# A change to a kernel

A Trainium2 kernel in raw Bass. Each change is traced through the code before it is run; then its result is given, and at the end why.

## The inputs

From the reference program:

~~~python
kernel_name = 'mk_adaln_ffn_d1_seqx_r4_cf9f3c'
_drawn_inputs = setup_inputs
def setup_inputs(seed: int=0):
    np.random.seed(seed)
    _w = jnp.asarray
    def _rec_inputs():
        import jax
        import jax.numpy as jnp
        _rk = jax.random.key(seed)
        x = -0.000125 + 0.9999 * jax.random.normal(jax.random.fold_in(_rk, 1), (128, 64, 256), jnp.float32)
        _lenS = 64 - jax.random.randint(jax.random.fold_in(_rk, 7), (128,), 0, max(1, 64 // 4) + 1, jnp.int32)
        _lenS2 = 64 - jax.random.randint(jax.random.fold_in(_rk, 8), (128,), 0, max(1, 64 // 4) + 1, jnp.int32)
        cond_1024 = 0.00513981 + 1.0024 * jax.random.normal(jax.random.fold_in(_rk, 11), (128, 256), jnp.float32)
        return (x, cond_1024)
    x, cond_1024 = _rec_inputs()
    def _L0_cond_setup():
        import jax, jax.numpy as jnp
        import numpy as np
        IN_FEATURES = 256
        OUT_FEATURES = 256
        BATCH = 32
        SEQ = 256
        EPS = 1e-08
        key = jax.random.key(seed)
        k1, k2, k3 = jax.random.split(key, 3)
        Efou = jax.random.normal(k1, (BATCH, SEQ, IN_FEATURES), dtype=jnp.float32)
        y = jax.random.normal(k2, (BATCH, IN_FEATURES), dtype=jnp.float32)
        weight = jax.random.normal(k3, (IN_FEATURES, OUT_FEATURES), dtype=jnp.float32)
        return {'Efou': Efou, 'y': y, 'weight': weight}
    _L0_cond_all = _L0_cond_setup()
    _L0_cond_in = {k: v for k, v in _L0_cond_all.items() if k in ('weight',)}
    del _L0_cond_all
    def _L0_ffn_setup():
        import jax, jax.numpy as jnp
        import numpy as np
        TOP_K = 2
        CAP_FACTOR = 1.25
        def _gelu(x):
            return 0.5 * x * (1.0 + jnp.tanh(jnp.sqrt(2.0 / jnp.pi) * (x + 0.044715 * x ** 3)))
        key = jax.random.key(seed)
        ks = jax.random.split(key, 6)
        B, S, D, F, E = (4, 512, 256, 1024, 8)
        return {'hidden_states': jax.random.normal(ks[0], (B, S, D), dtype=jnp.float32), 'wr': jax.random.normal(ks[1], (E, D), dtype=jnp.float32) * 0.02, 'w1': jax.random.normal(ks[2], (E, D, F), dtype=jnp.float32) * 0.02, 'b1': jnp.zeros((E, F), dtype=jnp.float32), 'w2': jax.random.normal(ks[3], (E, F, D), dtype=jnp.float32) * 0.02, 'b2': jnp.zeros((E, D), dtype=jnp.float32)}
    _L0_ffn_all = _L0_ffn_setup()
    _L0_ffn_in = {k: v for k, v in _L0_ffn_all.items() if k in ('wr', 'w1', 'b1', 'w2', 'b2')}
    del _L0_ffn_all
    return {'x': x, 'cond_1024': cond_1024, 'L0_cond_weight': _L0_cond_in['weight'], 'L0_ffn_wr': _L0_ffn_in['wr'], 'L0_ffn_w1': _L0_ffn_in['w1'], 'L0_ffn_b1': _L0_ffn_in['b1'], 'L0_ffn_w2': _L0_ffn_in['w2'], 'L0_ffn_b2': _L0_ffn_in['b2']}
def setup_inputs(seed=0):
    import zlib
    import numpy as np
    out = dict(_drawn_inputs(seed))
    spreads = {'L0_ffn_b1': (0.0, 0.305), 'L0_ffn_b2': (0.0, 0.1)}
    factors = {}
    for name, (base, spread) in spreads.items():
        noise = np.random.default_rng([zlib.crc32(name.encode()), seed]).standard_normal(out[name].shape)
        drawn = base * np.exp(spread * noise) if base else spread * noise
        out[name] = jnp.asarray(drawn.astype(out[name].dtype))
    for name, factor in factors.items():
        out[name] = (out[name] * factor).astype(out[name].dtype)
    return out
~~~

## The kernel

This version passes the check below. Parts that the changes do not touch are left out, as marked.

~~~python
from contextlib import ExitStack
import numpy as np
import concourse.bass as bass
from concourse import mybir
F32 = mybir.dt.float32
F32R = mybir.dt.float32r
BF16 = mybir.dt.bfloat16
I32 = mybir.dt.int32
ALU = mybir.AluOpType
ACT = mybir.ActivationFunctionType
AX_X = mybir.AxisListType.X
P = 128
B, S, D = 128, 64, 256
E, F, TOP_K = 8, 1024, 2
T = B * S
CAP = max(8, int(max(1, T * TOP_K // E) * 1.25))
KC = D // P
FC = F // P
EPS = 1e-8
TILES = 4
ROWS = TILES * P
GROUPS = T // ROWS
GB = ROWS // S
SUBS = 2
SLOTS = SUBS * P
BLOCKS = CAP // SLOTS
LEAST = 4
LAG = 3
TILES_E = CAP // P
COLS = E * TILES_E + SUBS
TABLE = P * COLS
RING = 4
OPEN = 2
assert CAP % SLOTS == 0 and ROWS == 512 and T % (4 * ROWS) == 0
WCOLS = KC * F
PIECE = 512
PIECES = 2 * WCOLS // PIECE
PAD = SUBS * P
NO_SLOT = float(1 << 22)
BIG = 3.0e38
def build(nc, x, cond, w, wr_t, w1, b1_t, w2, b2, ident, tri, expert_low, slot_base, token_ids,
          plan_consts, empty_table, out):
    hidden = nc.dram_tensor("hidden", [T + PAD, D], F32, kind="Internal").ap()
    table = nc.dram_tensor("table", [TABLE, 2], I32, kind="Internal").ap()
    x_rows = x.rearrange("b s d -> (b s) d").rearrange("(g j p) d -> g p j d", j=TILES, p=P)
    out_rows = out[0:T, :].rearrange("(g j p) d -> g p j d", j=TILES, p=P)
    hidden_rows = hidden[0:T, :].rearrange("(g j p) d -> g p j d", j=TILES, p=P)
    table_rows = table.rearrange("(p c) v -> p c v", p=P)
    w1_rows = w1.rearrange("e (k p) f -> e p k f", p=P)
    w2_rows = w2.rearrange("e (c p) d -> e p c d", p=P)
    with ExitStack() as ctx:
        def sb(name, shape, dt=F32):
            return ctx.enter_context(nc.sbuf_tensor("sb_" + name, shape, dt))
        def sem(name):
            return ctx.enter_context(nc.semaphore(name))
        bank = [ctx.enter_context(nc.psum_tensor(f"bank{i}", [P, 512], F32)) for i in range(8)]
# ... lines 57 to 60 left out
        low_sb = sb("expert_low", [P, E])
        base_sb = sb("slot_base", [P, E])
        ids_sb = sb("ids", [P, T // P], I32)
        cond_sb = sb("cond", [P, D])
        w_sb = sb("w", [P, KC, D])
        wsq_sb = sb("wsq", [P, KC, D])
        wr_sb = sb("wr", [P, KC, E])
        b1_sb = sb("b1", [P, E * FC])
        b2_sb = sb("b2", [P, E * D])
        warm_sb = sb("warm", [P, 1])
        b1_now = [sb(f"b1_now{u}", [P, FC]) for u in range(2)]
        zero_sb = sb("zero", [P, D])
        plan_sb = sb("plan_consts", [P, BLOCKS + (E + 1) * E])
        steps_e = sb("steps_e", [P, E, BLOCKS])
        count_e = sb("count_e", [P, E + 1])
        sums_e = sb("sums_e", [P, E + 1, E])
# ... lines 77 to 89 left out
        RE = [P, TILES, E]
# ... lines 91 to 97 left out
        before = sb("before", [P, E], BF16)
# ... lines 99 to 123 left out
        XT = KC * SLOTS
        xt_hi = sb("xt_hi", [P, XT], F32R)
        xt_lo = sb("xt_lo", [P, XT], F32R)
        h_raw = [sb(f"h_raw{i}", [P, SLOTS]) for i in range(RING)]
        h_hi = [sb(f"h_hi{i}", [P, SLOTS], F32R) for i in range(RING)]
        h_lo = [sb(f"h_lo{i}", [P, SLOTS], F32R) for i in range(RING)]
        y_sb = [sb(f"y{s}", [P, D]) for s in range(SUBS)]
        first_in = sem("first_in")
# ... lines 132 to 158 left out
        pay_ready = sem("pay_ready")
        pool_paced = sem("pool_paced")
        sp_paced = sem("sp_paced")
        bias_now = sem("bias_now")
        totals_done = sem("totals_done")
        plan_step = sem("plan_step")
        plan_ready = sem("plan_ready")
        first_loaded = sem("first_loaded")
        filled_ready = sem("filled_ready")
        table_loaded = sem("table_loaded")
        gather_listed = sem("gather_listed")
        add_listed = sem("add_listed")
        gathered_first = sem("gathered_first")
        gathered_third = sem("gathered_third")
        gathered = sem("gathered")
        w_hi_done = sem("w_hi_done")
        w_lo_done = sem("w_lo_done")
        xt_hi_done = sem("xt_hi_done")
        xt_ready = sem("xt_ready")
        xt_used = sem("xt_used")
        h_open = sem("h_open")
        gelu_done = sem("gelu_done")
        h_ready = sem("h_ready")
        y_done = sem("y_done")
        y_biased = sem("y_biased")
        y_ready = sem("y_ready")
        CONSTS = 5
        SPLIT_AT = (2, 3, 4, 5)
        assert PIECES == 2 * len(SPLIT_AT) and LEAST > LAG == 3 and BLOCKS < 16
        y_bank = [bank[2], bank[3]]
        h_bank = bank[4:8]
        out_filled = 16 * (SUBS + GROUPS)
        PEEL = 4
        FILLING = GROUPS - 3
        def plan_of(eng, e):
            both = eng.value_load(plan[0:1, bass.ds(e, 1)], min_val=0)
            before = both // 16
            return before, before + both % 16 + LEAST
        def all_blocks(eng, less=0):
            at = less * (E + 1) + E
            return eng.value_load(plan[0:1, at:at + 1], min_val=16 * (E * LEAST - less * LAG)) // 16
        block = ctx.enter_context(nc.Block())
        @block.sync
        def _(sp):
            sp.dma_start(cond_sb[:, :], cond).then_inc(first_in, 16)
            sp.dma_start(ident_sb[:, :], ident).then_inc(first_in, 16)
# ... lines 205 to 208 left out
            for s in range(SUBS):
                rows = slice(T + s * P, T + (s + 1) * P)
                sp.dma_start(hidden[rows, :], zero_sb[:, :]).then_inc(pad_zero, 16)
                sp.dma_start(out[rows, :], zero_sb[:, :]).then_inc(out_written, 16)
            def load_weights(e):
                sp.dma_start(w_raw[:, 0:WCOLS].rearrange("p (k f) -> p k f", k=KC),
                             w1_rows[e, :, :, :]).then_inc(w_loaded, 16)
                sp.dma_start(w_raw[:, WCOLS:2 * WCOLS].rearrange("p (c d) -> p c d", c=FC),
                             w2_rows[e, :, :, :]).then_inc(w_loaded, 16)
            load_weights(0)
            for tile, src in ((plan_sb, plan_consts), (b1_sb, b1_t),
                              (b2_sb, b2.rearrange("e d -> (e d)").partition_broadcast(P))):
                sp.dma_start(tile[:, :], src).then_inc(late_in, 16)
            def stage1(g, u, t, refill=True):
                sp.wait_ge(x_loaded[u], 16 * (t + 1))
                sp.dma_start(out_rows[g, :, :, :], x_sb[u][:, :, :]).then_inc(out_written, 16)
                if refill:
                    sp.wait_ge(out_written, 16 * (g + 1 + SUBS))
                    sp.sem_inc(sp_paced)
                    sp.wait_ge(t_done, g + 1)
                    sp.dma_start(x_sb[u][:, :, :], x_rows[g + 2, :, :, :]).then_inc(x_loaded[u], 16)
# ... lines 230 to 256 left out
        def _(pool):
            pool.wait_ge(table_empty, 16)
            def scatter(g, u, t):
                pool.wait_ge(pay_ready, g + 1)
                pool.sem_inc(pool_paced)
                for j in range(TILES):
                    for c in range(TOP_K):
                        pool.indirect_dma_start(
                            table, bass.IndirectOffsetOnAxis(slots[u][:, c, j:j + 1], axis=0),
                            pay[u][:, c, j, :], None, bounds_check=TABLE - 1, oob_is_err=False,
                        ).then_inc(scattered[u], 16)
            def gather(into=xg, block_ids=gather_ids, landed=gathered):
                for s in range(SUBS):
                    pool.indirect_dma_start(
                        into[:, s, :], None, hidden,
                        bass.IndirectOffsetOnAxis(block_ids[:, s:s + 1], axis=0),
                    ).then_inc(landed, 16)
            def list_block(k, tile):
                ids = table_sb[:, bass.ds(tile, SUBS), 0]
                pool.tensor_copy(gather_ids[:, :], ids)
                pool.tensor_copy(ids_ring[:, bass.ds((k % 4) * SUBS, SUBS)], ids).then_inc(gather_listed, 1)
            def first_blocks(source):
                pool.tensor_copy(ids_ring[:, 0:LAG * SUBS], source[:, 0:LAG * SUBS, 0]).then_inc(gather_listed, LAG)
                pool.wait_ge(gather_listed, LAG)
                gather(xg_first, ids_ring, gathered_first)
                gather(xg, ids_ring[:, SUBS:2 * SUBS])
                gather(xg_third, ids_ring[:, 2 * SUBS:], gathered_third)
# ... lines 284 to 293 left out
            for g in range(GROUPS - 2, GROUPS):
                scatter(g, g % 2, g // 2)
            def add_tile(b, s):
                pool.indirect_dma_start(
                    out, bass.IndirectOffsetOnAxis(add_ids[:, s:s + 1], axis=0),
                    y_sb[s][:, :], None, compute_op=ALU.add,
                ).then_inc(added, 16)
            def adds_landed(b):
                pool.wait_ge(added, b * (16 * SUBS) + 16 * SUBS)
                pool.sem_inc(y_free, SUBS)
            def begin_adds(b):
                pool.wait_ge(y_ready, b * SUBS + 1)
                pool.sem_inc(pool_paced)
                pool.tensor_copy(add_ids[:, :], ids_ring[:, bass.ds((b % 4) * SUBS, SUBS)]).then_inc(add_listed, 1)
                pool.wait_ge(add_listed, b + 1)
                pool.sem_inc(pool_paced)
                add_tile(b, 0)
            def end_adds(b):
                pool.wait_ge(y_ready, b * SUBS + 2)
                pool.sem_inc(pool_paced)
                add_tile(b, 1)
                adds_landed(b)
            def one_block(b, tile):
                k = b + LAG
                begin_adds(b)
                pool.wait_ge(t_done, GROUPS + k)
                pool.sem_inc(pool_paced)
                list_block(k, tile)
                pool.wait_ge(gather_listed, k + 1)
                pool.sem_inc(pool_paced)
                gather()
                end_adds(b)
            with pool.If(is_filled == 0):
                pool.wait_ge(pad_zero, 16 * SUBS)
                for u in range(2):
                    pool.wait_ge(hid_stored[u], 16 * (GROUPS // 2))
# ... lines 330 to 338 left out
            pool.wait_ge(table_loaded, 16)
            pool.sem_inc(y_free, SUBS)
            pool.wait_ge(out_written, out_filled)
            pool.wait_ge(plan_ready, 1)
# ... lines 343 to 345 left out
            with pool.Fori(1, E) as e:
                both = pool.value_load(plan[0:1, bass.ds(e + (E + 1), 1)], min_val=0)
                start = both // 16
                with pool.Fori(start, start + both % 16 + LEAST) as b:
                    one_block(b, e * TILES_E + (b - start) * SUBS)
            rest = all_blocks(pool, less=1)
            one_block(rest, E * TILES_E)
            for i in (1, 2):
                begin_adds(rest + i)
                end_adds(rest + i)
        @block.tensor
        def _(pe):
            def transpose_x(u, count):
                pe.wait_ge(x_loaded[u], count)
                for k in range(KC):
                    for j in range(TILES):
                        mm = pe.transpose(bank[k][:, j * P:(j + 1) * P], x_sb[u][:, j, k * P:(k + 1) * P],
                                          ident_sb[:, :])
                mm.then_inc(t_done, 1)
            pe.wait_ge(first_in, 16 * 3)
            for k in range(KC):
# ... lines 367 to 375 left out
            def positions(g):
                pe.wait_ge(mask_ready, g + 1)
                if isinstance(g, int) and g == FILLING:
                    pe.matmul(bank[7][:, TILES * E:TILES * E + 1], ones_sb[:, :], before[:, 0:1],
                              start=True, stop=True)
                pe.matmul(bank[7][:, 0:TILES * E], tri_sb[:, :], mask[:, :, :].rearrange("p j e -> p (j e)"),
                          start=True, stop=False)
                for j in range(1, TILES):
                    pe.matmul(bank[7][:, j * E:TILES * E], ones_sb[:, :],
                              mask[:, 0:TILES - j, :].rearrange("p j e -> p (j e)"), start=False, stop=False)
                pe.matmul(bank[7][:, 0:TILES * E].rearrange("p (j e) -> p j e", e=E), ones_sb[:, :],
                          before[:, :].unsqueeze(1).to_broadcast(RE), start=False, stop=True).then_inc(pos_done, 1)
            def stage1(g, u, t, more=True):
                pe.wait_ge(xs_ready, KC * (g + 1))
                for o in range(KC):
                    for k in range(KC):
                        mm = pe.matmul(bank[2 + o][:, :], w_sb[:, k, o * P:(o + 1) * P], xs_t[:, k, :],
                                       start=(k == 0), stop=(k == KC - 1))
                    mm.then_inc(m_done, 1)
                if not (isinstance(g, int) and g == 0):
                    positions(g - 1)
                if more:
                    transpose_x(1 - u, 16 * (t + u + 1))
                pe.wait_ge(hid_ready, KC * (g + 1))
                for j in range(TILES):
                    for k in range(KC):
                        mm = pe.matmul(bank[6][:, j * E:(j + 1) * E], hid_t[:, k, j * P:(j + 1) * P],
                                       wr_sb[:, k, :], start=(k == 0), stop=(k == KC - 1))
                mm.then_inc(l_done, 1)
                if not (isinstance(g, int) and g == 0):
                    pe.wait_ge(hid_copied, 2 * g)
                for j in range(TILES):
                    for k in range(KC):
                        mm = pe.transpose(bank[4 + j // 2][:, (j % 2) * D + k * P:(j % 2) * D + (k + 1) * P],
                                          hid_t[:, k, j * P:(j + 1) * P], ident_sb[:, :])
                mm.then_inc(back_done, 1)
            for g in range(2):
                stage1(g, g, 0)
            with pe.Fori(1, GROUPS // 2 - 1) as t:
                for u in range(2):
                    stage1(t * 2 + u, u, t)
            for g in range(GROUPS - 2, GROUPS):
                stage1(g, g % 2, g // 2, more=(g < GROUPS - 1))
            positions(GROUPS - 1)
            for j in range(TILES):
                pe.matmul(bank[6][:, 0:E], ones_sb[:, :], mask[:, j, :], start=(j == 0), stop=False)
            pe.matmul(bank[6][:, 0:E], ones_sb[:, :], before[:, :], start=False, stop=True)\
                .then_inc(totals_done, 1)
            def transpose_block(rows=xg):
                for k in range(KC):
                    for s in range(SUBS):
                        mm = pe.transpose(bank[0][:, k * SLOTS + s * P:k * SLOTS + (s + 1) * P],
                                          rows[:, s, k * P:(k + 1) * P], ident_sb[:, :])
                mm.then_inc(t_done, 1)
            def first_product(u, f):
                h = h_bank[f % RING][:, 0:SLOTS]
                for k in range(KC):
                    cols = slice(k * F + f * P, k * F + (f + 1) * P)
                    rows = slice(k * SLOTS, (k + 1) * SLOTS)
                    pe.matmul(h, w_hi[u][:, cols], xt_hi[:, rows], start=(k == 0), stop=False)
                    pe.matmul(h, w_hi[u][:, cols], xt_lo[:, rows], start=False, stop=False)
                    mm = pe.matmul(h, w_lo[u][:, cols], xt_hi[:, rows], start=False, stop=(k == KC - 1))
                if f == FC - 1:
                    mm.then_inc(xt_used, 1)
                if f < RING:
                    mm.then_inc(h_open, 1)
            def second_product(u, f):
                cols = slice(WCOLS + f * D, WCOLS + (f + 1) * D)
                for s in range(SUBS):
                    hi = h_hi[f % RING][:, s * P:(s + 1) * P]
                    lo = h_lo[f % RING][:, s * P:(s + 1) * P]
                    y = y_bank[s][:, 0:D]
                    pe.matmul(y, hi, w_hi[u][:, cols], start=(f == 0), stop=False)
                    pe.matmul(y, hi, w_lo[u][:, cols], start=False, stop=False)
                    mm = pe.matmul(y, lo, w_hi[u][:, cols], start=False, stop=(f == FC - 1))
                    if f == FC - 1:
                        mm.then_inc(y_done, 1)
                if f < FC - RING:
                    mm.then_inc(h_open, 1)
            def one_block(u, u_next, b, weights=None):
                first_product(u, 2)
                first_product(u, 3)
                pe.wait_ge(gathered, b * (16 * SUBS) + 16 * SUBS)
                transpose_block()
                pe.wait_ge(h_ready, b * FC + 1)
                first_product(u, 4)
                pe.wait_ge(h_ready, b * FC + 2)
                second_product(u, 0)
                first_product(u, 5)
                second_product(u, 1)
                pe.wait_ge(h_ready, b * FC + 4)
                first_product(u, 6)
                second_product(u, 2)
                first_product(u, 7)
                second_product(u, 3)
                pe.wait_ge(h_ready, b * FC + 6)
                second_product(u, 4)
                second_product(u, 5)
                if weights is not None:
                    pe.wait_ge(w_lo_done, weights)
                pe.wait_ge(xt_ready, b + 2)
                first_product(u_next, 0)
                pe.wait_ge(h_ready, b * FC + 8)
                second_product(u, 6)
                first_product(u_next, 1)
                second_product(u, 7)
            pe.wait_ge(gathered_first, 16 * SUBS)
            transpose_block(xg_first)
            pe.wait_ge(w_lo_done, PIECES)
            pe.wait_ge(xt_ready, 1)
            for f in range(OPEN):
                first_product(0, f)
            pe.wait_ge(plan_ready, 1)
            with pe.Fori(0, E // 2) as pair:
                for u in range(2):
                    start, end = plan_of(pe, pair * 2 + u)
                    with pe.Fori(start, end - 1) as b:
                        one_block(u, u, b)
                    one_block(u, 1 - u, end - 1, PIECES * (pair * 2 + u + 2))
        @block.scalar
        def _(act):
            act.dma_start(x_sb[0][:, :, :], x_rows[0, :, :, :]).then_inc(x_loaded[0], 16)
            act.dma_start(wr_sb[:, :, :], wr_t.rearrange("(k p) e -> p k e", p=P)).then_inc(const_in, 16)
            for tile, src in ((low_sb, expert_low), (tri_f, tri), (base_sb, slot_base), (ids_sb, token_ids)):
                act.dma_start(tile[:, :], src).then_inc(const_in, 16)
            act.wait_ge(set_dve, 7)
            act.activation(root_t[:, :], var_t[:, :], ACT.Sqrt).then_inc(set_act, 1)
            def split_piece(u, i, n_loaded):
                if i == 0:
                    act.wait_ge(w_loaded, n_loaded)
                cols = slice(i * PIECE, (i + 1) * PIECE)
                act.copy(w_hi[u][:, cols], w_raw[:, cols]).then_inc(w_hi_done, 1)
            for i in range(PIECES):
                split_piece(0, i, 32)
            def stage1(g, u, t):
                act.wait_ge(back_done, g + 1)
                if not (isinstance(t, int) and t == 0):
                    act.wait_ge(hid_stored[u], 16 * t)
                for h in range(2):
                    act.copy(hid_sb[u][:, 2 * h:2 * h + 2, :].rearrange("p j d -> p (j d)"),
                             bank[4 + h][:, :]).then_inc(hid_copied, 1)
                act.wait_ge(hid_copied, 2 * (g + 1))
                act.dma_start(hidden_rows[g, :, :, :], hid_sb[u][:, :, :]).then_inc(hid_stored[u], 16)
                act.wait_ge(gap_ready, g + 1)
                act.activation(ratio[:, :], gap[:, :], ACT.Exp).then_inc(ratio_ready, 1)
            for g in range(2):
                stage1(g, g, 0)
            with act.Fori(1, GROUPS // 2) as t:
                for u in range(2):
                    stage1(t * 2 + u, u, t)
            def split_rows():
                act.copy(xt_hi[:, :], bank[0][:, :]).then_inc(xt_hi_done, 1)
            act.wait_ge(late_in, 16 * 3)
            act.activation(warm_sb[:, :], zero_sb[:, 0:1], ACT.Gelu_apprx_tanh)
            act.wait_ge(t_done, GROUPS + 1)
            split_rows()
            act.wait_ge(plan_ready, 1)
            def gelu(u, b, f):
                act.wait_ge(h_open, b * FC + (f + 1))
                for h in (h_raw, h_hi):
                    ins = act.activation(h[f % RING][:, :], h_bank[f % RING][:, 0:SLOTS], ACT.Gelu_apprx_tanh,
                                         bias=b1_now[u][:, f:f + 1])
                ins.then_inc(gelu_done, 1)
            def one_block(u, e, b, piece0):
                for f in range(FC):
                    gelu(u, b, f)
                    if f == 6:
                        act.wait_ge(xt_used, b + 1)
                        split_rows()
                    if piece0 is not None and f in SPLIT_AT:
                        split_piece(1 - u, piece0 + SPLIT_AT.index(f), 32 * (e + 2))
            with act.Fori(0, E // 2) as pair:
                for u in range(2):
                    e = pair * 2 + u
                    act.copy(b1_now[u][:, :], b1_sb[:, bass.ds(e * FC, FC)]).then_inc(bias_now, 1)
                    act.wait_ge(bias_now, e + 1)
                    start, end = plan_of(act, e)
                    for j in range(2):
                        one_block(u, e, start + j, j * len(SPLIT_AT))
                    with act.Fori(start + 2, end) as b:
                        one_block(u, e, b, None)
            n_all = all_blocks(act)
            for f in range(2):
                gelu(0, n_all, f)
        @block.vector
        def _(dve):
            def by_batch(tile, k, g):
                return tile[:, k, bass.ds(g * GB, GB)].unsqueeze(2).to_broadcast([P, GB, S])
            def scale_x(g):
                dve.wait_ge(t_done, g + 1)
                for k in range(KC):
                    dve.tensor_tensor(xs_t[:, k, :].rearrange("p (b s) -> p b s", s=S),
                                      bank[k][:, :].rearrange("p (b s) -> p b s", s=S),
                                      by_batch(ys_t, k, g), ALU.mult).then_inc(xs_ready, 1)
            dve.memset(zero_sb[:, :], 0.0).then_inc(set_dve, 1)
            dve.memset(ones_sb[:, :], 1.0)
            dve.memset(before[:, :], 0.0)
            dve.wait_ge(first_in, 16 * 3)
            scale = 1.0 / float(np.sqrt(np.float32(D)))
            dve.tensor_tensor(wsq_sb[:, :, :], w_sb[:, :, :], w_sb[:, :, :], ALU.mult).then_inc(set_dve, 1)
            dve.wait_ge(set_pe, 1)
            ys_flat = ys_t[:, :, :].rearrange("p k b -> p (k b)")
            ysq_flat = ysq_t[:, :, :].rearrange("p k b -> p (k b)")
            d_flat = d_t[:, :, :].rearrange("p k b -> p (k b)")
            dve.tensor_scalar(ys_flat, bank[7][:, 0:KC * B], scale, None, ALU.mult).then_inc(set_dve, 1)
            dve.wait_ge(set_dve, 3)
            dve.tensor_tensor(ysq_flat, ys_flat, ys_flat, ALU.mult).then_inc(set_dve, 3)
            scale_x(0)
            dve.wait_ge(set_pe, 2)
            dve.tensor_scalar(var_t[:, :], bank[6][:, 0:KC * B], EPS, None, ALU.add).then_inc(set_dve, 1)
            dve.wait_ge(set_act, 1)
            dve.reciprocal(root_t[:, :], root_t[:, :]).then_inc(set_dve, 1)
# ... lines 588 to 591 left out
            dve.wait_ge(set_dve, 10)
            dve.tensor_scalar(tmp_t[:, :], tmp_t[:, :], -0.5, 1.5, ALU.mult, ALU.add).then_inc(set_dve, 1)
            dve.wait_ge(set_dve, 11)
            dve.tensor_tensor(d_flat, tmp_t[:, :], root_t[:, :], ALU.mult).then_inc(set_dve, 1)
            dve.wait_ge(set_dve, 12)
            def split_piece(u, i, count):
                cols = slice(i * PIECE, (i + 1) * PIECE)
                dve.wait_ge(w_hi_done, count)
                dve.tensor_tensor(w_lo[u][:, cols], w_raw[:, cols], w_hi[u][:, cols].bitcast(F32),
                                  ALU.subtract).then_inc(w_lo_done, 1)
            dve.wait_ge(const_in, 16 * CONSTS)
            dve.tensor_copy(tri_sb[:, :], tri_f[:, :]).then_inc(set_dve, 1)
            STEPS = 20
            low3 = low_sb[:, :].unsqueeze(1).to_broadcast(RE)
            base3 = base_sb[:, :].unsqueeze(1).to_broadcast(RE)
            def over_e(a):
                return a.unsqueeze(2).to_broadcast(RE)
            SPLIT_GROUPS = (0, GROUPS - 1)
            def scale_hidden(g):
                for o in range(KC):
                    dve.wait_ge(m_done, KC * g + (o + 1))
                    dve.tensor_tensor(hid_t[:, o, :].rearrange("p (b s) -> p b s", s=S),
                                      bank[2 + o][:, :].rearrange("p (b s) -> p b s", s=S),
                                      by_batch(d_t, o, g), ALU.mult).then_inc(hid_ready, 1)
            def route(g, u, t, choose=True, list_last=True):
                count = [0]
                def mark(ins):
                    count[0] += 1
                    ins.then_inc(step, 1)
                    return count[0]
                def after(n):
                    dve.wait_ge(step, g * STEPS + n)
                def whole(make, *args):
                    with nc.allow_low_precision(reason="whole numbers below 2**24"):
                        return make(*args)
                def begin_list():
# ... lines 628 to 643 left out
                    if choose:
                        after(k)
                        dve.tensor_tensor(before[:, :], before[:, :], of_group[:, :], ALU.add).then_inc(counted, 1)
                    if not (isinstance(t, int) and t == 0):
                        dve.wait_ge(scattered[u], (16 * TOP_K * TILES) * t)
# ... lines 649 to 684 left out
                if list_last:
                    after(n)
                    whole(dve.scalar_tensor_tensor, slots[u][:, :, :], low_bits[:, :, :], float(COLS),
                          high_bits[:, :, :], ALU.mult, ALU.add).then_inc(pay_ready, 1)
                if not choose:
                    return
# ... lines 691 to 700 left out
                one = mark(dve.tensor_tensor(hit[:, :, :], rest[:, :, :], over_e(top[:, 1, :]), ALU.is_equal))
                dve.tensor_tensor(gap[:, :], top[:, 1, :], top[:, 0, :], ALU.subtract).then_inc(gap_ready, 1)
                after(one)
                one = mark(dve.tensor_tensor(hit[:, :, :], hit[:, :, :], low3, ALU.mult))
# ... lines 705 to 708 left out
                after(one)
                ins = dve.tensor_tensor(mask[:, :, :], first[:, :, :], second[:, :, :], ALU.add)
                if STEPS > count[0]:
                    dve.sem_inc(step, STEPS - count[0])
                ins.then_inc(mask_ready, 1)
            def stage1(g, u, t, more=True):
                scale_hidden(g)
                if more:
                    scale_x(g + 1)
                route(g, 1 - u, t - 1 + u, list_last=not (isinstance(g, int) and g == 0))
            for g in range(PEEL):
                stage1(g, g % 2, g // 2)
# ... lines 721 to 727 left out
            dve.wait_ge(totals_done, 1)
            dve.tensor_tensor(steps_e[:, :, :], bank[6][:, 0:E].unsqueeze(2).to_broadcast([P, E, BLOCKS]),
                              plan_sb[:, 0:BLOCKS].unsqueeze(1).to_broadcast([P, E, BLOCKS]),
                              ALU.is_gt).then_inc(plan_step, 1)
            dve.wait_ge(plan_step, 1)
            dve.tensor_reduce(count_e[:, 0:E], steps_e[:, :, :], AX_X, ALU.add)
            dve.memset(count_e[:, E:E + 1], 0.0).then_inc(plan_step, 1)
            dve.wait_ge(plan_step, 2)
            dve.tensor_scalar(count_e[:, 0:E], count_e[:, 0:E], float(LEAST), None, ALU.max).then_inc(plan_step, 1)
            dve.wait_ge(plan_step, 3)
            dve.tensor_tensor(sums_e[:, :, :], count_e[:, 0:E].unsqueeze(1).to_broadcast([P, E + 1, E]),
                              plan_sb[:, BLOCKS:].rearrange("p (a e) -> p a e", e=E),
                              ALU.mult).then_inc(plan_step, 1)
            dve.wait_ge(plan_step, 4)
            dve.tensor_reduce(before_e[:, :], sums_e[:, :, :], AX_X, ALU.add).then_inc(plan_step, 1)
            dve.tensor_scalar(count_e[:, 0:E], count_e[:, 0:E], -float(LEAST), None, ALU.add).then_inc(plan_step, 1)
            dve.wait_ge(plan_step, 6)
            with nc.allow_low_precision(reason="whole numbers below 2**24"):
                dve.scalar_tensor_tensor(plan[:, 0:E + 1], before_e[:, :], 16.0, count_e[:, :], ALU.mult, ALU.add)
                dve.scalar_tensor_tensor(plan_f[:, :], before_e[:, :], 16.0, count_e[:, :],
                                         ALU.mult, ALU.add).then_inc(plan_step, 1)
                dve.wait_ge(plan_step, 7)
                dve.tensor_scalar(plan[:, E + 1:], plan_f[:, :], -16.0 * LAG, None, ALU.add).then_inc(plan_ready, 1)
            def split_rows(b):
                dve.wait_ge(xt_hi_done, b + 1)
                dve.tensor_tensor(xt_lo[:, :], bank[0][:, :], xt_hi[:, :].bitcast(F32), ALU.subtract).then_inc(xt_ready, 1)
            def split_chunk(b, f):
                dve.wait_ge(gelu_done, b * FC + (f + 1))
                dve.tensor_tensor(h_lo[f % RING][:, :], h_raw[f % RING][:, :],
                                  h_hi[f % RING][:, :].bitcast(F32), ALU.subtract).then_inc(h_ready, 1)
            for i in range(len(SPLIT_GROUPS), PIECES):
                split_piece(0, i, i + 1)
            split_rows(0)
            dve.wait_ge(plan_ready, 1)
            for f in range(2):
                split_chunk(0, f)
            def one_block(u, e, b, tile, piece0):
                for f in range(2, FC):
                    split_chunk(b, f)
                    if f == 6:
                        split_rows(b + 1)
                    if piece0 is not None and f in SPLIT_AT:
                        i = piece0 + SPLIT_AT.index(f)
                        split_piece(1 - u, i, PIECES * (e + 1) + (i + 1))
                split_chunk(b + 1, 0)
                for s in range(SUBS):
                    dve.wait_ge(y_free, b * SUBS + (s + 1))
                    dve.wait_ge(y_done, b * SUBS + (s + 1))
                    dve.tensor_tensor(y_sb[s][:, :], y_bank[s][:, 0:D], b2_sb[:, bass.ds(e * D, D)],
                                      ALU.add).then_inc(y_biased, 1)
                split_chunk(b + 1, 1)
                dve.wait_ge(table_loaded, 16)
                for s in range(SUBS):
                    dve.wait_ge(y_biased, b * SUBS + (s + 1))
                    dve.tensor_scalar(y_sb[s][:, :], y_sb[s][:, :],
                                      table_sb.bitcast(F32)[:, bass.ds(tile + s, 1), 1],
                                      None, ALU.mult).then_inc(y_ready, 1)
            with dve.Fori(0, E // 2) as pair:
                for u in range(2):
                    e = pair * 2 + u
                    start, end = plan_of(dve, e)
                    for j in range(2):
                        one_block(u, e, start + j, e * TILES_E + j * SUBS, j * len(SPLIT_AT))
                    with dve.Fori(start + 2, end) as b:
                        one_block(u, e, b, e * TILES_E + (b - start) * SUBS, None)
def constants():
    p = np.arange(P)
    empty = np.zeros((TABLE, 2), np.int32)
    empty[:, 0] = T + np.arange(TABLE) // COLS + P * (np.arange(TABLE) % COLS % SUBS)
    more_than = np.arange(BLOCKS) * SLOTS
    earlier = np.arange(E)[None, :] < np.arange(E + 1)[:, None]
    return {
        "ident": np.eye(P, dtype=np.float32),
        "tri": (p[:, None] <= p[None, :]).astype(np.float32),
        "expert_low": np.tile(np.arange(E, dtype=np.float32) - E, (P, 1)),
        "slot_base": np.tile(np.arange(E, dtype=np.float32) * CAP - 1, (P, 1)),
        "token_ids": (np.arange(T // P, dtype=np.int32)[None, :] * P + p[:, None].astype(np.int32)),
        "plan_consts": np.tile(np.concatenate([more_than, earlier.ravel()]).astype(np.float32), (P, 1)),
        "empty_table": empty,
    }
def kernel(x, cond_1024, L0_cond_weight, L0_ffn_wr, L0_ffn_w1, L0_ffn_b1, L0_ffn_w2, L0_ffn_b2):
    import concourse.bacc as bacc
    from concourse.bass_utils import run_bass_kernel_spmd
    arrays = {
        "x": x,
        "cond": cond_1024,
        "w": L0_cond_weight,
        "wr_t": np.asarray(L0_ffn_wr).T,
        "w1": L0_ffn_w1,
        "b1_t": np.asarray(L0_ffn_b1).reshape(E, FC, P).transpose(2, 0, 1).reshape(P, E * FC),
        "w2": L0_ffn_w2,
        "b2": L0_ffn_b2,
        **constants(),
    }
    arrays = {f"in_{k}": np.ascontiguousarray(v) for k, v in arrays.items()}
    nc = bacc.Bacc("TRN2", target_bir_lowering=False, num_devices=1)
    args = [nc.dram_tensor(k, v.shape, mybir.dt.from_np(v.dtype), kind="ExternalInput").ap()
            for k, v in arrays.items()]
    out = nc.dram_tensor("out_rows", (T + PAD, D), F32, kind="ExternalOutput").ap()
# ... lines 827 to 830 left out
~~~

## The check

Each version is built for the chip and then run in the instruction-level simulator with its race detector on. The run must end, and the outputs must be finite and agree with the reference within bounds. A version can fail by a data race, a semaphore race, a deadlock, NaN or inf, wrong values, a read of memory that it has not written, or a refusal by the build. The simulator fills memory that was never written with NaN and refuses most reads of bytes that still belong to an earlier tile. The race detector takes semaphore waits and drains, with what follows from them, as order. Queue order serves between TensorE's matmuls and transposes, except in the row-tile case below; on another engine it does not order a compute instruction's write after an earlier compute instruction's read, whatever the distance. It also counts as data races, when nothing orders them, two engines on one PSUM bank and 32-partition quadrant, reads included; two matmuls from different row tiles of one tiling mode into one bank and quadrant; and two Pool instructions in which different Q7 cores both read or both write the same 16 partitions, the cores being counted from each operand's start partition. A wait on an engine's compute instruction covers its earlier compute instructions. Most reads of SBUF or PSUM bytes last written under another tensor's name are refused, padding included.

## Change 1, to the kernel above

~~~diff
--- before.py
+++ after.py
@@ -21,17 +21,18 @@
 ROWS = TILES * P
 GROUPS = T // ROWS
 GB = ROWS // S
-SUBS = 2
+SUBS = 3
 SLOTS = SUBS * P
-BLOCKS = CAP // SLOTS
+BLOCKS = -(-CAP // SLOTS)
 LEAST = 4
 LAG = 3
-TILES_E = CAP // P
+TILES_E = BLOCKS * SUBS
 COLS = E * TILES_E + SUBS
 TABLE = P * COLS
 RING = 4
+H_BANKS = 3
 OPEN = 2
-assert CAP % SLOTS == 0 and ROWS == 512 and T % (4 * ROWS) == 0
+assert ROWS == 512 and T % (4 * ROWS) == 0
 WCOLS = KC * F
 PIECE = 512
 PIECES = 2 * WCOLS // PIECE
@@ -175,18 +176,18 @@
         w_lo_done = sem("w_lo_done")
         xt_hi_done = sem("xt_hi_done")
         xt_ready = sem("xt_ready")
-        xt_used = sem("xt_used")
         h_open = sem("h_open")
         gelu_done = sem("gelu_done")
         h_ready = sem("h_ready")
         y_done = sem("y_done")
-        y_biased = sem("y_biased")
+        y_read = sem("y_read")
         y_ready = sem("y_ready")
         CONSTS = 5
         SPLIT_AT = (2, 3, 4, 5)
         assert PIECES == 2 * len(SPLIT_AT) and LEAST > LAG == 3 and BLOCKS < 16
-        y_bank = [bank[2], bank[3]]
-        h_bank = bank[4:8]
+        x_bank = [bank[0], bank[1]]
+        y_bank = [bank[2], bank[3], bank[6]]
+        h_bank = [bank[4], bank[5], bank[7]]
         out_filled = 16 * (SUBS + GROUPS)
         PEEL = 4
         FILLING = GROUPS - 3
@@ -424,21 +425,18 @@
             def transpose_block(rows=xg):
                 for k in range(KC):
                     for s in range(SUBS):
-                        mm = pe.transpose(bank[0][:, k * SLOTS + s * P:k * SLOTS + (s + 1) * P],
+                        mm = pe.transpose(x_bank[k][:, s * P:(s + 1) * P],
                                           rows[:, s, k * P:(k + 1) * P], ident_sb[:, :])
                 mm.then_inc(t_done, 1)
             def first_product(u, f):
-                h = h_bank[f % RING][:, 0:SLOTS]
+                h = h_bank[f % H_BANKS][:, 0:SLOTS]
                 for k in range(KC):
                     cols = slice(k * F + f * P, k * F + (f + 1) * P)
                     rows = slice(k * SLOTS, (k + 1) * SLOTS)
                     pe.matmul(h, w_hi[u][:, cols], xt_hi[:, rows], start=(k == 0), stop=False)
                     pe.matmul(h, w_hi[u][:, cols], xt_lo[:, rows], start=False, stop=False)
                     mm = pe.matmul(h, w_lo[u][:, cols], xt_hi[:, rows], start=False, stop=(k == KC - 1))
-                if f == FC - 1:
-                    mm.then_inc(xt_used, 1)
-                if f < RING:
-                    mm.then_inc(h_open, 1)
+                mm.then_inc(h_open, 1)
             def second_product(u, f):
                 cols = slice(WCOLS + f * D, WCOLS + (f + 1) * D)
                 for s in range(SUBS):
@@ -450,39 +448,41 @@
                     mm = pe.matmul(y, lo, w_hi[u][:, cols], start=False, stop=(f == FC - 1))
                     if f == FC - 1:
                         mm.then_inc(y_done, 1)
-                if f < FC - RING:
-                    mm.then_inc(h_open, 1)
+            def bank_read(b, f):
+                pe.wait_ge(gelu_done, b * FC + (f + 1))
+            def chunk_split(b, f):
+                pe.wait_ge(h_ready, b * FC + (f + 1))
             def one_block(u, u_next, b, weights=None):
                 first_product(u, 2)
-                first_product(u, 3)
                 pe.wait_ge(gathered, b * (16 * SUBS) + 16 * SUBS)
                 transpose_block()
-                pe.wait_ge(h_ready, b * FC + 1)
-                first_product(u, 4)
-                pe.wait_ge(h_ready, b * FC + 2)
+                bank_read(b, 0)
+                first_product(u, 3)
+                pe.wait_ge(y_read, b * SUBS + SUBS)
+                chunk_split(b, 0)
                 second_product(u, 0)
-                first_product(u, 5)
-                second_product(u, 1)
-                pe.wait_ge(h_ready, b * FC + 4)
-                first_product(u, 6)
-                second_product(u, 2)
-                first_product(u, 7)
-                second_product(u, 3)
-                pe.wait_ge(h_ready, b * FC + 6)
-                second_product(u, 4)
-                second_product(u, 5)
+                for f in range(4, FC):
+                    bank_read(b, f - 3)
+                    first_product(u, f)
+                    chunk_split(b, f - 3)
+                    second_product(u, f - 3)
+                chunk_split(b, FC - 3)
+                second_product(u, FC - 3)
                 if weights is not None:
                     pe.wait_ge(w_lo_done, weights)
-                pe.wait_ge(xt_ready, b + 2)
+                pe.wait_ge(xt_ready, b * KC + 2 * KC)
+                bank_read(b, FC - 2)
                 first_product(u_next, 0)
-                pe.wait_ge(h_ready, b * FC + 8)
-                second_product(u, 6)
+                chunk_split(b, FC - 2)
+                second_product(u, FC - 2)
+                bank_read(b, FC - 1)
                 first_product(u_next, 1)
-                second_product(u, 7)
+                chunk_split(b, FC - 1)
+                second_product(u, FC - 1)
             pe.wait_ge(gathered_first, 16 * SUBS)
             transpose_block(xg_first)
             pe.wait_ge(w_lo_done, PIECES)
-            pe.wait_ge(xt_ready, 1)
+            pe.wait_ge(xt_ready, KC)
             for f in range(OPEN):
                 first_product(0, f)
             pe.wait_ge(plan_ready, 1)
@@ -524,7 +524,8 @@
                 for u in range(2):
                     stage1(t * 2 + u, u, t)
             def split_rows():
-                act.copy(xt_hi[:, :], bank[0][:, :]).then_inc(xt_hi_done, 1)
+                for k in range(KC):
+                    act.copy(xt_hi[:, k * SLOTS:(k + 1) * SLOTS], x_bank[k][:, 0:SLOTS]).then_inc(xt_hi_done, 1)
             act.wait_ge(late_in, 16 * 3)
             act.activation(warm_sb[:, :], zero_sb[:, 0:1], ACT.Gelu_apprx_tanh)
             act.wait_ge(t_done, GROUPS + 1)
@@ -533,14 +534,14 @@
             def gelu(u, b, f):
                 act.wait_ge(h_open, b * FC + (f + 1))
                 for h in (h_raw, h_hi):
-                    ins = act.activation(h[f % RING][:, :], h_bank[f % RING][:, 0:SLOTS], ACT.Gelu_apprx_tanh,
+                    ins = act.activation(h[f % RING][:, :], h_bank[f % H_BANKS][:, 0:SLOTS], ACT.Gelu_apprx_tanh,
                                          bias=b1_now[u][:, f:f + 1])
                 ins.then_inc(gelu_done, 1)
             def one_block(u, e, b, piece0):
                 for f in range(FC):
                     gelu(u, b, f)
                     if f == 6:
-                        act.wait_ge(xt_used, b + 1)
+                        act.wait_ge(h_open, b * FC + FC)
                         split_rows()
                     if piece0 is not None and f in SPLIT_AT:
                         split_piece(1 - u, piece0 + SPLIT_AT.index(f), 32 * (e + 2))
@@ -749,8 +750,11 @@
                 dve.wait_ge(plan_step, 7)
                 dve.tensor_scalar(plan[:, E + 1:], plan_f[:, :], -16.0 * LAG, None, ALU.add).then_inc(plan_ready, 1)
             def split_rows(b):
-                dve.wait_ge(xt_hi_done, b + 1)
-                dve.tensor_tensor(xt_lo[:, :], bank[0][:, :], xt_hi[:, :].bitcast(F32), ALU.subtract).then_inc(xt_ready, 1)
+                for k in range(KC):
+                    rows = slice(k * SLOTS, (k + 1) * SLOTS)
+                    dve.wait_ge(xt_hi_done, b * KC + (k + 1))
+                    dve.tensor_tensor(xt_lo[:, rows], x_bank[k][:, 0:SLOTS], xt_hi[:, rows].bitcast(F32),
+                                      ALU.subtract).then_inc(xt_ready, 1)
             def split_chunk(b, f):
                 dve.wait_ge(gelu_done, b * FC + (f + 1))
                 dve.tensor_tensor(h_lo[f % RING][:, :], h_raw[f % RING][:, :],
@@ -758,6 +762,7 @@
             for i in range(len(SPLIT_GROUPS), PIECES):
                 split_piece(0, i, i + 1)
             split_rows(0)
+            dve.sem_inc(y_read, SUBS)
             dve.wait_ge(plan_ready, 1)
             for f in range(2):
                 split_chunk(0, f)
@@ -774,11 +779,11 @@
                     dve.wait_ge(y_free, b * SUBS + (s + 1))
                     dve.wait_ge(y_done, b * SUBS + (s + 1))
                     dve.tensor_tensor(y_sb[s][:, :], y_bank[s][:, 0:D], b2_sb[:, bass.ds(e * D, D)],
-                                      ALU.add).then_inc(y_biased, 1)
+                                      ALU.add).then_inc(y_read, 1)
                 split_chunk(b + 1, 1)
                 dve.wait_ge(table_loaded, 16)
                 for s in range(SUBS):
-                    dve.wait_ge(y_biased, b * SUBS + (s + 1))
+                    dve.wait_ge(y_read, b * SUBS + (SUBS + s + 1))
                     dve.tensor_scalar(y_sb[s][:, :], y_sb[s][:, :],
                                       table_sb.bitcast(F32)[:, bass.ds(tile + s, 1), 1],
                                       None, ALU.mult).then_inc(y_ready, 1)
@@ -800,7 +805,7 @@
         "ident": np.eye(P, dtype=np.float32),
         "tri": (p[:, None] <= p[None, :]).astype(np.float32),
         "expert_low": np.tile(np.arange(E, dtype=np.float32) - E, (P, 1)),
-        "slot_base": np.tile(np.arange(E, dtype=np.float32) * CAP - 1, (P, 1)),
+        "slot_base": np.tile(np.arange(E, dtype=np.float32) * (TILES_E * P) - 1, (P, 1)),
         "token_ids": (np.arange(T // P, dtype=np.int32)[None, :] * P + p[:, None].astype(np.int32)),
         "plan_consts": np.tile(np.concatenate([more_than, earlier.ravel()]).astype(np.float32), (P, 1)),
         "empty_table": empty,
~~~

### Trace

1. The hunks in order.
- Constants: SUBS 2→3, SLOTS 256→384, BLOCKS by ceiling, TILES_E = BLOCKS * SUBS, new H_BANKS = 3, divisibility assert dropped.
- Semaphores: `xt_used` and `y_biased` gone, `y_read` new. `x_bank` = banks 0, 1; `y_bank` = 2, 3, 6; `h_bank` = 4, 5, 7.
- PE: transposes go to `x_bank[k]`, first products to `h_bank[f % H_BANKS]`, and every first product increments `h_open`. `one_block` is reordered with waits on `gelu_done`, `h_ready`, `y_read`, `xt_ready`.
- ACT: row split per k, gelu reads the three-bank ring, `xt_used` wait becomes `h_open`.
- DVE: row split per k, `sem_inc(y_read, SUBS)`, bias add increments `y_read`, and the scale waits on it shifted by SUBS.
- Host: `slot_base` spacing becomes TILES_E * P.
- No hunk touches the Pool block.

2. Sizes. T = 8192, CAP = int(2048 * 1.25) = 2560. BLOCKS = ceil(2560/384) = 7, TILES_E = 21, COLS = 171, TABLE = 21888. `BLOCKS < 16` holds. PAD = 384; `empty[:, 0]` reaches at most T + 127 + 256 = T + 383, inside T + PAD. Column e*21 + 3b + s has residue s mod 3, so the padding rows of one block are distinct. The slot computation and the shapes of `ids_ring`, `gather_ids`, `add_ids`, `xg` and `table_sb` are on left-out lines. The printed growth is xt 2 KiB, h 6 KiB, y 1 KiB per partition; the total cannot be formed.

3. PSUM widths. A first product writes 384 fp32 = 1536 bytes, and a transpose set fills columns 0:384 of one bank; both fit the 2 KiB bank that the Trainium skill's PSUM page allows one matmul.

4. Are banks 1, 6, 7 free when taken? Bank 1 was read by `scale_x`, whose `xs_ready` PE waited on in stage1. Bank 6 holds the totals, read by DVE into `steps_e` before `plan_ready`; PE passes `pe.wait_ge(plan_ready, 1)` before any second product. Bank 7 is first reused by `first_product(u, 2)`, also after that wait, and a wait on DVE's instruction covers its earlier ones. Banks 4 and 5 were copied by ACT before its first `split_rows()`, whose `xt_hi_done` DVE waits for before it raises the `xt_ready` that PE waits for ahead of its first products. No conflict.

5. The h bank ring. f = 0..7 takes ring entries 0,1,2,0,1,2,0,1. f = 3 follows `bank_read(b, 0)`; f = 4..7 follow `bank_read(b, 1)` to `bank_read(b, 4)`. The next block's f = 0 reuses entry 0, last used by f = 6, after `bank_read(b, FC - 2)`; f = 1 reuses entry 1 after `bank_read(b, FC - 1)`; f = 2 reuses entry 2, last read for f = 5, already covered. All reuse is guarded.

6. The SBUF ring of four. gelu 4 overwrites entry 0; its wait is `h_open` b*8+5, raised by `first_product(4)`, which PE issues after `second_product(u, 0)`, itself after `chunk_split(b, 0)`. gelu 5 similarly follows second product 1. The next f = 0 overwrites entry 0 of f = 4; second products 4 and 5 precede `first_product(u_next, 0)`. For the next f = 2 and 3, second products 6 and 7 precede those first products. This closes on both the PE and the DVE reader.

7. Row split. ACT after gelu 6 waits `h_open` b*8+8, so first product 7, the last reader of `xt`, has finished. ACT raises `xt_hi_done` to 2(b+1)+1 and +2; DVE's `split_rows(b + 1)` waits exactly those. ACT may read bank 1 while DVE reads bank 0, which are different banks. PE waits `xt_ready` 2b+4 before reading the rows, and writes x banks again only afterwards. Does PE's own order block this? First product 7 needs only gelu 4 and chunk split 3, neither of which needs the new rows. It makes progress.

8. `y_read`. Before block 0 it is 3, and PE's wait for b*3+3 = 3 passes. After block 0's three bias adds it is 6; the scale waits for 4, 5, 6, and PE in block 1 waits for 6. The same queue makes all increments, and each threshold names the right add. Its counts agree.

9. The third subtile on Pool. SUBS is now 3, but the printed adds are written out singly. `begin_adds(b)` does `add_tile(b, 0)`; `end_adds(b)` waits `y_ready` b*3+2, does `add_tile(b, 1)`, then calls `adds_landed(b)`. Is there any `add_tile(b, 2)`? `one_block` calls only `begin_adds`, the listing, the gather and `end_adds`; the tail loop calls only `begin_adds` and `end_adds`. None is printed.

10. Count `added` for b = 0. Each `add_tile` ends in `.then_inc(added, 16)`. Two tiles give 32. `adds_landed(0)` does `pool.wait_ge(added, b * (16 * SUBS) + 16 * SUBS)` = 48. With SUBS = 2 the threshold was 32 and matched, so the unchanged code had no surplus increments from elsewhere. Now the value stays at 32 while Pool, the issuer of the adds, is the one blocked. No later printed instruction of another engine increments `added`.

11. Does block 0 get that far? `y_free` receives 3 from `pool.sem_inc(y_free, SUBS)`, so DVE passes its three `y_free` waits. PE raises `y_done` three times, since `second_product` loops over SUBS. `y_ready` reaches 3, so Pool passes 1 and 2. Pool waits `t_done` GROUPS + 3 for k = 3: transposes of blocks 0, 1 and 2 raise it. Block 2's transpose is in PE's block 1, whose `y_read` wait for 6 comes later and is met by block 0. Its `gathered` threshold for block b = 0 is 48 from the initial `xg` gather. For b = 1 the threshold is 96, while the rows of block 2 come from `gathered_third`; the handling sits in left-out lines or in a later gather, and either way Pool ends blocked by step 10 at the latest.

12. Correction to step 11: the printed `one_block` of PE waits only `gathered`, with `xg`, so block 1's transpose depends on a further DMA by Pool, and the role of `xg_third` is not visible (lines 330 to 338 are left out). This does not alter the shortage: every complete block needs 48 on `added` and gets 32.

13. Consequence. DVE in block 1 waits `y_free` 4, which only `adds_landed(0)` raises; PE then starves on later `y_read` and `h_ready`, and ACT on `h_open`. All engines stop. Wrong output from the missing third tile would follow only if the run ended, which it does not. No race was found in the stretch before the stop.

14. Weighing. The printed shortage of 16 per block on `added` is certain on every schedule. Ring, bank and `y_read` changes hold. Residual doubt lies in unseen buffer shapes, which could refuse the build first, and in an unseen access before block 0 ends. The forecast is a hang in the first block's `adds_landed`.

Verdict before the run: it deadlocks (chance of passing: 3 in 100).

### Result

The version deadlocked.

~~~text
DeadlockException: Deadlock detected!
simulate(): machine quiescent with 7 timeline(s) still parked — deadlock:
  Core 0: PL waits for an instruction of its own.
  The program has branches, so an instruction said to be still to come may never run.
  Core 0: PL is stuck at I-486 (EventSemaphore, just after kernel.py:298): added (Sem116) is 32 and must be >= 48. PL I-432 (DMACopy, kernel.py:298) adds 16 on each pass of its loop, and PL is stuck in that loop at I-486; 9 more instructions would add to it.
  Core 0: PE is stuck at I-1103 (EventSemaphore, just before kernel.py:446): y_read (Sem154) is 6 and must be >= 9. DVE I-3126 (TensorTensor, kernel.py:781) adds 1 on each pass of its loop, and DVE is stuck in that loop at I-3253; 17 more instructions would add to it.
  Core 0: DVE is stuck at I-3253 (EventSemaphore, just before kernel.py:781): y_free (Sem117) is 3 and must be >= 4. PL I-486 (EventSemaphore, just after kernel.py:298) would add 3, but PL is stuck at it; 4 more instructions would add to it.
  Core 0: SP is stuck at I-3898 (FusedRegOps, just before kernel.py:215): w_lo_done (Sem147) is 16 and must be >= 24. DVE I-3069 (TensorTensor, kernel.py:601) adds 1 on each pass of its loop, and DVE is stuck in that loop at I-3253; 15 more instructions would add to it.
  Core 0: ACT is stuck at I-2071 (Activation, kernel.py:537): h_open (Sem150) is 20 and must be >= 21. PE I-1075 (Matmult, kernel.py:438) adds 1 on each pass of its loop, and PE is stuck in that loop at I-1103; 31 more instructions would add to it.
~~~

## Trying a fix

Steps 9 and 10 found it: `begin_adds` and `end_adds` issue two tiles, so `added` is 32 where Pool's `adds_landed(0)` needs 48. DVE's `y_free` 3 against 4 follows. With `SUBS = 3`, `end_adds` must also wait for and add `y_sb[2]`; lowering 48 would lose its rows.

~~~diff
--- before.py
+++ after.py
@@ -311,7 +311,8 @@
                 add_tile(b, 0)
             def end_adds(b):
-                pool.wait_ge(y_ready, b * SUBS + 2)
-                pool.sem_inc(pool_paced)
-                add_tile(b, 1)
+                for s in range(1, SUBS):
+                    pool.wait_ge(y_ready, b * SUBS + (s + 1))
+                    pool.sem_inc(pool_paced)
+                    add_tile(b, s)
                 adds_landed(b)
             def one_block(b, tile):
~~~

Each block now puts 3 * 16 = 48 on `added`, and tile 2 is read only after `y_ready` b*3+3. `adds_landed` then frees DVE, whose bias adds free PE, ACT and SP. The three tiles of a block name distinct padding rows. `pool_paced` gains one increment per block, and no printed wait reads it. The first fault may have hidden another in later blocks or in left-out slot and buffer lines, but the printed counts close. Chance of passing: 83 in 100.

The patched version passed the check.

The run confirms that the patched version ends with correct outputs; it was not run on a chip. The patch cures the fault: the loop adds the rows of every subtile after the first, which `begin_adds` adds, and leaves the threshold of 48 as it is. It gives up no overlap and no part of the change, and the printed code shows no further place to mend. The ring, bank and `y_read` hunks passed only together, so none is proven alone.

## Why change 1 failed

A wait whose missing increments stand after it on the same queue never ends. The rule comes from the code and the message. Before the change, two written-out adds met a threshold computed from `SUBS = 2`, so they agreed only by the value of the constant.

A chip would hang too, because the Trainium skill's DMA page has each DMA raise its semaphore by 16 on completion, and two give no more than 32; not run.

The trace in hindsight. The forecast of a hang was right, and steps 9 and 10 decided it.

Step 7 is false in "First product 7 needs only gelu 4 and chunk split 3". PE's queue also puts it behind `gathered` and behind `pe.wait_ge(y_read, b * SUBS + SUBS)`. The latter is where PE stopped in block 2, with ACT one short on `h_open`.

Step 13 is wrong to name `h_ready` among the waits on which PE starves. PE stopped at `y_read` 9, and the `h_ready` wait behind it, for 17, was already met, because DVE runs `split_chunk(b + 1, 0)` in block 1 before the `y_free` wait that held it.

Steps 11 and 12 left the early gathers open because lines there are left out. The first result settles this: PE reached block 2's `y_read` wait, so it had passed the `gathered` waits before it. The doubt in step 14 about a build refusal or an earlier access is settled too, since that run reached Pool's wait. The patched version's pass shows that the missing add hid no second failure from the check.

To carry over. When a constant that counts subtiles changes, look on every engine, in blocks the diff leaves alone too, for calls written out once per subtile, and compare their summed increments with each wait computed from that constant.
